# A change to a kernel

A Trainium2 kernel in raw Bass. Each change is traced through the code before it is run; then its result is given, and at the end why.

## The inputs

From the reference program:

~~~python
kernel_name = 'mk_vit_tower_cls_d1_tok_img768_r4_3d304e'
~~~

The reference program's inputs, by name, type and shape:

~~~text
x: float32 [128, 224, 224, 3]
cls_tok: float32 [1, 1, 192]
L0_tok_W: float32 [3840, 192]
L0_tok_b: float32 [192]
L0_attn_Wq: float32 [192, 192]
L0_attn_Wk: float32 [192, 192]
L0_attn_Wv: float32 [192, 192]
L0_attn_Wo: float32 [192, 192]
L0_attn_anchor_w: float32 [6, 32, 6]
L0_attn_anchors: float32 [6, 6]
L0_attn_lam: float32 [6]
L0_ffn_weight_t: int8 [192, 192]
L0_ffn_bias: float32 [192]
~~~

## The kernel

This version passes the check below. Parts that the changes do not touch are left out, as marked.

~~~python
from contextlib import ExitStack
import concourse.bass as bass
from concourse import mybir
F32 = mybir.dt.float32
F32R = mybir.dt.float32r
BF16 = mybir.dt.bfloat16
I8 = mybir.dt.int8
ALU = mybir.AluOpType
ACT = mybir.ActivationFunctionType
AX_X = mybir.AxisListType.X
B, IMG, CH = 128, 224, 3
PT = 16
G = IMG // PT
HR = PT // 2
D = 192
H, HD = 6, 32
HG = H // 2
NTOK = G * G + 1
# ... lines 19 to 24 stand in the diff
LN_EPS = 1e-5
SCALE = HD ** -0.5
ACT_INV = 50.0
EFF = 0.02 * 0.01
MAGIC = 12582912.0
GROUPS = 5
INTERIOR, LEFT, RIGHT = range(3)
Q, K, V, O = range(4)
class At:
# ... lines 34 to 38 left out
    def fixed(self):
# ... lines 40 to 48 left out
    def reuses(self, slots):
        return not self.fixed or self.n >= slots
    def count(self, per, more):
        return self.k * (self.mod * per) + (self.r * per + more)
    def landed(self, per):
        return (self.k + (self.r // self.mod + 1)) * per
    def before(self, per):
        return (self.k + self.r // self.mod) * per
def vit_block(nc, x, cls_tok, tok_w, tok_b, wq, wk, wv, wo, anchor_w, anchors, lam, ffn_w, ffn_b, out):
    h_dram = nc.dram_tensor("h_scratch", (B, TP, D), F32).ap()
    xn_dram = nc.dram_tensor("xn_scratch", (B, TP, D), F32).ap()
    x_rows = x.rearrange("b (t r) w c -> t b (r w c)", r=PT)
    with ExitStack() as ctx:
        def sb(name, shape, dt=F32, where=ctx):
            return where.enter_context(nc.sbuf_tensor(name, shape, dt))
        def sem(name):
# ... lines 65 to 72 stand in the diff
        with ExitStack() as tokens:
            build_tokens(nc, locals())
# ... lines 75 to 130 stand in the diff
                pool.wait_ge(zeroed, 1)
# ... lines 132 to 213 stand in the diff
    h_t = sb("h_t", [B, 2, G + 1, D], F32, tokens)
    xn_t = sb("xn_t", [B, G + 1, D], F32, tokens)
    low_sum = sb("low_sum", [B, 2, D], F32, tokens)
    stats = sb("stats", [B, 2, G + 1, 6], F32, tokens)
    ln = sb("ln", [B, 2, 8, G + 1], F32, tokens)
    reordered = sem("reordered")
    turned = sem("turned")
    hi_made = sem("hi_made")
    lo_made = sem("lo_made")
    embedded = sem("embedded")
    low_made = sem("low_made")
# ... lines 225 to 233 left out
    def rows(eng, step):
# ... lines 235 to 240 left out
            step(At(0, t, 2))
    def kept_rows(t, rh):
        return int(t.fixed and ((rh == 0 and t.n == 0) or (rh == 1 and t.n == G - 1)))
    LN_PER = 10
    with nc.Block() as block:
# ... lines 246 to 254 stand in the diff
        def _(pe):
            def embed(t, j):
                p = j % 2
                pe.wait_ge(hi_made, t.count(G, j + 1))
                pe.wait_ge(lo_made, t.count(G, j + 1))
                if not (t.fixed and t.n == 0 and j < 2):
                    pe.wait_ge(h_made, t.count(G, j - 1))
                col = LEFT if j == 0 else RIGHT if j == G - 1 else INTERIOR
                acc = token_bank(p)
                for c in range(6):
                    rh, ch = c // 3, c % 3
# ... lines 266 to 270 left out
                    if c == 5:
                        last = pe.matmul(acc[:, 0:2 * D], xt_hi[:, p, c, :], e.rearrange("p i d -> p (i d)"),
                                         start=False, stop=True)
                last.then_inc(embedded, 1)
            def step(t):
                for j in range(G):
# ... lines 277 to 280 left out
                    for c in range(6):
                        rh, ch = c // 3, c % 3
# ... lines 283 to 293 left out
        def _(act):
            def high_part(t, j):
                p = j % 2
                act.wait_ge(turned, t.count(G, j + 1))
                if not (t.fixed and t.n == 0 and j < 2):
                    act.wait_ge(embedded, t.count(G, j - 1))
                for rh in range(2):
                    last = nc.scalar.activation(xt_hi[:, p, 3 * rh:3 * rh + 3, :],
                                                turned_bank(p, rh)[:, 0:3 * B].rearrange("p (c b) -> p c b", b=B),
                                                ACT.Copy)
                last.then_inc(hi_made, 1)
            def step(t):
                act.wait_ge(x_landed[t.slot], t.landed(16))
                pix = x_t[:, t.slot, :].rearrange("b (r g c k) -> b g k r c", r=PT, g=G, c=PT)
                for j in range(G):
                    p = j % 2
                    if not (t.fixed and t.n == 0 and j < 2):
                        act.wait_ge(turned, t.count(G, j - 1))
                    for rh in range(2):
                        last = nc.scalar.activation(x_p[:, p, rh, :, :].rearrange("b k (r c) -> b k r c", c=PT),
                                                    pix[:, j, :, rh * HR:(rh + 1) * HR, :], ACT.Copy)
                    last.then_inc(reordered, 1)
                    if j > 0:
                        high_part(t, j - 1)
                    elif not (t.fixed and t.n == 0):
                        high_part(t.plus(-1), G - 1)
                if t.fixed and t.n == G - 1:
                    high_part(t, G - 1)
            rows(act, step)
# ... lines 323 to 370 left out
        def _(pool):
# ... lines 372 to 375 left out
            def step(t):
# ... lines 377 to 383 left out
                def link(ins):
                    at[0] += 1
                    ins.then_inc(ln_step, 1)
                    pool.wait_ge(ln_step, t.count(LN_PER, at[0]))
                    pool.sem_inc(passed, 1)
# ... lines 389 to 400 left out
                for j in range(T):
                    last = nc.gpsimd.tensor_scalar(xn_t[:, j, :], h_t[:, p, j, :], ln[:, p, 7, j:j + 1],
# ... lines 403 to 406 left out
                if first:
                    pool.dma_start(h_dram[:, 0, :], h_t[:, 0, G, :]).then_inc(cls_landed, 16)
                    pool.dma_start(xn_dram[:, 0, :], xn_t[:, G, :]).then_inc(xn_stored, 16)
                at_token = t.n * G + 1
                pool.dma_start(h_dram[:, bass.ds(at_token, G), :], h_t[:, p, 0:G, :]).then_inc(h_stored[p], 16)
                pool.dma_start(xn_dram[:, bass.ds(at_token, G), :], xn_t[:, 0:G, :]).then_inc(xn_stored, 16)
            rows(pool, step)
            pool.wait_ge(pads_stored, 32)
            pool.wait_ge(cls_landed, 32)
            for p in range(2):
# ... lines 417 to 432 stand in the diff
    k_lo = tile("k_lo", [DC, NS, 2, TP], F32R)
    q_st = tile("q_st", [ST + 2, NS, H, TP], F32R)
    k_st = tile("k_st", [ST + 2, NS, H, TP], F32R)
    vals = tile("vals", [TC, NS, 2, 2, HG * (OW + HD)])
    neg_max = tile("neg_max", [TC, NS, 2, H])
    max_parts = tile("max_parts", [TC, NS, 2, 2 * H], F32R)
    max_rows = tile("max_rows", [2 * H, NS, TP], F32R)
# ... lines 440 to 442 left out
    att = tile("att", [TC, NS, 2, D])
    a_hi = tile("a_hi", [DC, NS, 2, TP], F32R)
    a_lo = tile("a_lo", [DC, NS, 2, TP], F32R)
# ... lines 446 to 450 left out
    qx = tile("qx", [TC, NS, 2, D])
    qx_t = tile("qx_t", [DC, NS, 2, TP], BF16)
    y = tile("y", [TC, NS, 2, D])
    S_BANK, T_BANK, O_BANK, MISC = banks[0:2], banks[2:4], banks[4], banks[5:8]
    def wide(bank, parts):
        return bank[0:parts, 0:2 * TP].rearrange("p (a n) -> p a n", a=2)
    def rows(bank):
        return bank[0:TC, 0:2 * D].rearrange("p (a n) -> p a n", a=2)
    xn_landed = [sem(f"xn_landed{i}") for i in range(NS)]
# ... lines 460 to 463 left out
    consts = sem("consts")
    xt_done, qp_done, kp_done, vp_done, scored, mt_done = map(sem, (
        "xt_done", "qp_done", "kp_done", "vp_done", "scored", "mt_done"))
    st_done, av_done, back_done, at_done, op_done, qt_done, ff_done = map(sem, (
        "st_done", "av_done", "back_done", "at_done", "op_done", "qt_done", "ff_done"))
    xhi_done, qhi_done, khi_done, v_done, exp_done, mrow_done, ot_done, ahi_done, qxt_done = map(sem, (
        "xhi_done", "qhi_done", "khi_done", "v_done", "exp_done", "mrow_done", "ot_done", "ahi_done", "qxt_done"))
    xlo_done, qlo_done, klo_done, max_done, mpart_done, alo_done = map(sem, (
# ... lines 472 to 476 left out
    def images(eng, step):
        first, last = 2 * NS, B - 2 - NS
# ... lines 479 to 486 left out
    with nc.Block() as block:
        @block.sync
        def _(sp):
            def stack(n, dst, row, src):
                sp.dma_start(dst[row * HD:(row + 1) * HD, n.slot, :, :].bitcast(F32), src[:, n.slot, :, :].bitcast(F32))\
                    .then_inc(stacked[n.slot], 16)
# ... lines 493 to 500 stand in the diff
                    load_xn(d)
                if ahead.within(B):
                    load_xn(ahead)
                if b.within(B):
                    if b.reuses(NS):
                        sp.wait_ge(h1_done, b.count(1, 1 - NS))
                    sp.dma_start(h_in[:, b.slot, :, :], h_dram[b.n].rearrange("(c p) d -> p c d", p=TC))\
                        .then_inc(h_landed[b.slot], 16)
                if d.within(B):
                    if d.reuses(NS):
                        sp.wait_ge(st_done, d.count(H, H - H * NS))
# ... lines 512 to 521 left out
                if a.within(B):
                    sp.wait_ge(mrow_done, a.count(1, 1))
                    sp.dma_start(q_st[ST:ST + 2, a.slot, :, :].bitcast(F32), max_rows[:, a.slot, :].bitcast(F32)).then_inc(max_landed[a.slot], 16)
                if e.within(B):
                    sp.wait_ge(y_done, e.count(1, 1))
                    sp.dma_start(out[e.n, 0:TC, :], y[:, e.slot, 0, :]).then_inc(y_stored[e.slot], 16)
                    sp.dma_start(out[e.n, TC:NTOK, :], y[0:NTOK - TC, e.slot, 1, :]).then_inc(y_stored[e.slot], 16)
            images(sp, step)
            for n in range(B - NS, B):
                sp.wait_ge(y_stored[n % NS], 32 * (n // NS + 1))
        @block.tensor
        def _(pe):
# ... lines 534 to 564 stand in the diff
                    pe.wait_ge(stacked[n.slot], n.landed(96))
                if n.reuses(1) or h >= 2:
                    pe.wait_ge(max_done, n.count(H, h - 1))
                for c in range(2):
                    last = pe.matmul(S_BANK[h % 2][0:TC, c * TP:(c + 1) * TP],
                                     q_st[0:ST, n.slot, h, c * TC:(c + 1) * TC], k_st[0:ST, n.slot, h, :],
                                     start=True, stop=True)
                last.then_inc(scored, 1)
            def score_t(n, h):
                if h == 0:
                    pe.wait_ge(max_landed[n.slot], n.landed(16))
                if n.reuses(1) or h >= 2:
                    pe.wait_ge(exp_done, n.count(H, h - 1))
                for c in range(2):
                    last = pe.matmul(T_BANK[h % 2][0:TC, c * TP:(c + 1) * TP],
# ... lines 580 to 582 left out
            def attend(n, h):
# ... lines 584 to 589 left out
                for kc in range(2):
                    kk = TC if kc == 0 else NTOK - TC
                    last = pe.matmul(O_BANK[0:OW, g * TP:(g + 1) * TP],
# ... lines 593 to 595 left out
                last.then_inc(av_done, 1)
            def turn_back(n):
                pe.wait_ge(ot_done, n.count(1, 1))
                for c in range(2):
                    for g in range(2):
                        last = pe.transpose(O_BANK[0:TC, (2 * c + g) * OW:(2 * c + g + 1) * OW],
                                            o_t[:, n.slot, g, c * TC:(c + 1) * TC], ident[0:OW, 0:OW])
                last.then_inc(back_done, 1)
            def step(i):
# ... lines 605 to 615 stand in the diff
                if has_c:
                    turn_back(c)
                if has_b:
                    score_t(b, 0)
# ... lines 620 to 626 stand in the diff
                if has_c:
# ... lines 628 to 634 stand in the diff
                    attend(b, 0)
                if has_a:
                    score(a, 4)
                if has_d:
                    pe.wait_ge(xhi_done, d.count(1, 1))
                    pe.wait_ge(xlo_done, d.count(1, 1))
                    project_wide(MISC[0], d, Q).then_inc(qp_done, 1)
                if has_e:
# ... lines 643 to 649 stand in the diff
                    score(a, 5)
                if has_b:
                    attend(b, 1)
                    score_t(b, 3)
                if has_e:
                    pe.wait_ge(qxt_done, e.count(1, 1))
                    for cc in range(2):
                        for ic in range(2):
                            last = pe.matmul(MISC[1][0:TC, cc * D:(cc + 1) * D],
                                             qx_t[:, e.slot, ic, cc * TC:(cc + 1) * TC], ffn_w_bf[:, ic, :],
                                             start=ic == 0, stop=ic == 1)
                    last.then_inc(ff_done, 1)
                if has_d:
                    pe.wait_ge(qhi_done, d.count(1, 1))
                    pe.wait_ge(qlo_done, d.count(1, 1))
                    project_wide(MISC[0], d, K).then_inc(kp_done, 1)
# ... lines 666 to 672 stand in the diff
                    score_t(b, 5)
                if has_a:
                    pe.wait_ge(mpart_done, a.count(2, 2))
                    if has_c:
                        pe.wait_ge(h1_done, c.count(1, 1))
                    for cc in range(2):
                        last = pe.transpose(MISC[2][0:2 * H, cc * TC:(cc + 1) * TC],
                                            max_parts[:, a.slot, cc, :].bitcast(F32), ident[0:TC, 0:TC])
                    last.then_inc(mt_done, 1)
                if has_b:
# ... lines 683 to 689 stand in the diff
            def copy(dst, src, done, **affine):
                nc.scalar.activation(dst, src, ACT.Copy, **affine).then_inc(done, 1)
            def exps(n, h):
                act.wait_ge(st_done, n.count(H, h + 1))
                if n.reuses(1) or h >= NS:
                    act.wait_ge(av_done, n.count(H, h + 1 - NS))
                nc.scalar.activation(probs[:, h % NS, :, :], wide(T_BANK[h % 2], TC), ACT.Exp).then_inc(exp_done, 1)
            def step(i):
                d, a, b, c, e = (i.plus(j) for j in (2, 1, 0, -1, -2))
                has_d, has_a, has_b, has_c, has_e = (n.within(B) for n in (d, a, b, c, e))
                if has_c:
                    act.wait_ge(av_done, c.count(H, H))
                    if c.reuses(NS):
                        act.wait_ge(back_done, c.count(1, 1 - NS))
                    copy(o_t[:, c.slot, :, :], wide(O_BANK, OW), ot_done)
                if has_d:
# ... lines 706 to 712 stand in the diff
                    act.wait_ge(vp_done, a.count(1, 1))
                    if a.reuses(NS):
                        act.wait_ge(av_done, a.count(H, H - H * NS))
                    for cc in range(2):
                        last = nc.scalar.activation(
                            vals[:, a.slot, cc, :, :].rearrange("p g (j w) -> p g j w", j=HG)[:, :, :, 0:HD],
                            MISC[1][0:TC, cc * D:(cc + 1) * D].rearrange("p (g j d) -> p g j d", g=2, j=HG), ACT.Copy)
                    last.then_inc(v_done, 1)
# ... lines 721 to 753 left out
        def _(dve):
            def low_part(dst, bank, hi, done):
                nc.vector.tensor_tensor(dst, wide(bank, DC), hi.bitcast(F32), ALU.subtract).then_inc(done, 1)
            def maxima(n, h):
# ... lines 758 to 760 left out
                nc.vector.tensor_reduce(out=neg_max[:, n.slot, :, h], in_=wide(S_BANK[h % 2], TC)[:, :, 0:NTOK],
                                        axis=AX_X, op=ALU.max, negate=True).then_inc(max_done, 1)
            def step(i):
# ... lines 764 to 767 left out
                if has_c:
# ... lines 769 to 771 left out
                    nc.vector.reciprocal(inv, heads[:, :, HG * HD:OW]).then_inc(sum_done, 1)
                    dve.wait_ge(sum_done, c.count(1, 1))
                    if c.reuses(NS):
                        dve.wait_ge(at_done, c.count(1, 1 - NS))
                    nc.vector.tensor_tensor(att[:, c.slot, :, :].rearrange("p c (g j d) -> p (c g) j d", g=2, j=HG),
                                            heads[:, :, 0:HG * HD].rearrange("p q (j d) -> p q j d", j=HG),
                                            inv.unsqueeze(3).broadcast_to([TC, 4, HG, HD]),
                                            ALU.mult).then_inc(norm_done, 1)
                if has_a:
                    maxima(a, 1)
                if has_d:
# ... lines 783 to 789 stand in the diff
                    dve.wait_ge(ln2_step, e.count(LN2_PER, LN2_PER))
                    nc.vector.tensor_scalar(qx[:, e.slot, :, :], qx[:, e.slot, :, :], ACT_INV, MAGIC, ALU.mult,
                                            ALU.add).then_inc(quant_done, 1)
                if has_a:
# ... lines 794 to 829 left out
                if has_c:
# ... lines 831 to 834 left out
                    nc.vector.tensor_tensor(h1[:, c.slot, :, :], rows(MISC[2]), h_in[:, c.slot, :, :],
                                            ALU.add).then_inc(h1_done, 1)
                    dve.wait_ge(h1_done, c.count(1, 1))
                    for cc in range(2):
                        last = nc.vector.bn_stats(st2[:, c.slot, cc, :], h1[:, c.slot, cc, :])
                    last.then_inc(st2_done, 1)
            nc.vector.memset(vals[:], 0.0).then_inc(consts, 1)
            dve.wait_ge(consts, 1)
            for j in range(HG):
# ... lines 844 to 851 stand in the diff
            def step(i):
                c = i.plus(-1)
                if not c.within(B):
                    return
                pool.wait_ge(st2_done, c.count(1, 1))
                st = st2[:, c.slot, :, :]
                v = [ln2[:, c.slot, j, :] for j in range(9)]
                at = [0]
                def link(ins):
                    at[0] += 1
                    ins.then_inc(ln2_step, 1)
                    pool.wait_ge(ln2_step, c.count(LN2_PER, at[0]))
                    pool.sem_inc(passed, 1)
                link(nc.gpsimd.tensor_tensor(v[0], st[:, :, 1], st[:, :, 4], ALU.add))
                link(nc.gpsimd.tensor_tensor(v[1], st[:, :, 1], st[:, :, 4], ALU.subtract))
                link(nc.gpsimd.tensor_tensor(v[2], st[:, :, 2], st[:, :, 5], ALU.add))
                link(nc.gpsimd.tensor_tensor(v[3], v[1], v[1], ALU.mult))
                link(nc.gpsimd.tensor_scalar(v[4], v[2], 1.0 / D, LN_EPS, ALU.mult, ALU.add))
                link(nc.gpsimd.tensor_scalar(v[5], v[3], 0.25, 0.0, ALU.mult, ALU.add))
                link(nc.gpsimd.tensor_tensor(v[4], v[4], v[5], ALU.add))
                link(nc.gpsimd.tensor_tensor(v[6], v[4], minus_half[0:TC, 0:2], ALU.pow))
                link(nc.gpsimd.tensor_scalar(v[7], v[0], -0.5, 0.0, ALU.mult, ALU.add))
                if c.reuses(NS):
                    pool.wait_ge(qt_done, c.count(1, 1 - NS))
                    pool.sem_inc(passed, 1)
                for cc in range(2):
                    nc.gpsimd.tensor_scalar(qx[:, c.slot, cc, :], h1[:, c.slot, cc, :], v[7][:, cc:cc + 1],
                                            v[6][:, cc:cc + 1], ALU.add, ALU.mult).then_inc(ln2_step, 1)
                if c.reuses(NS):
                    pool.wait_ge(y_done, c.count(1, 1 - NS))
                nc.gpsimd.tensor_tensor(hb[:, c.slot, :, :], h1[:, c.slot, :, :],
                                        ffn_bias[:].unsqueeze(1).broadcast_to([TC, 2, D]), ALU.add).then_inc(hb_done, 1)
            images(pool, step)
# ... lines 885 to 906 left out
~~~

## The check

Each version is built for the chip and then run in the instruction-level simulator with its race detector on. The run must end, and the outputs must be finite and agree with the reference within bounds. A version can fail by a data race, a semaphore race, a deadlock, NaN or inf, wrong values, a read of memory that it has not written, or a refusal by the build. The simulator fills memory that was never written with NaN and refuses most reads of bytes that still belong to an earlier tile.

## Change 1, to the kernel above

~~~diff
--- before.py
+++ after.py
@@ -19,6 +19,9 @@
 TP = NTOK + 1
 TC = TP // 2
 DC = D // 2
+DA = 128
+DB = D - DA
+BIAS_LO = 96
 NF = HR * PT
 OW = HG * (HD + 1)
 EA = 6
@@ -65,8 +68,12 @@
             return ctx.enter_context(nc.semaphore(name))
         banks = [ctx.enter_context(nc.psum_tensor(f"bank{i}", [128, 512], F32)) for i in range(8)]
         ident = sb("ident", [128, 128])
-        w_hi = sb("w_hi", [DC + 1, 4, 2, D], F32R)
-        w_lo = sb("w_lo", [DC + 1, 4, 2, D], F32R)
+        wa_hi = sb("wa_hi", [DA, 3, D], F32R)
+        wa_lo = sb("wa_lo", [DA, 3, D], F32R)
+        wb = sb("wb", [2 * DB, 3, D], F32R)
+        wb_key = sb("wb_key", [BIAS_LO + 1, D], F32R)
+        wo_hi = sb("wo_hi", [DC, 2, D], F32R)
+        wo_lo = sb("wo_lo", [DC, 2, D], F32R)
         ffn_w_bf = sb("ffn_w_bf", [DC, 2, D], BF16)
         ffn_bias = sb("ffn_bias", [TC, D])
         minus_half = sb("minus_half", [128, 16])
@@ -75,56 +82,83 @@
         with ExitStack() as attention:
             build_attention(nc, locals())
 def build_tokens(nc, s):
-    (ctx, tokens, sb, sem, banks, ident, w_hi, w_lo, ffn_w_bf, ffn_bias, minus_half, h_dram, xn_dram, x_rows) = (
-        s[n] for n in ("ctx", "tokens", "sb", "sem", "banks", "ident", "w_hi", "w_lo", "ffn_w_bf", "ffn_bias",
-                       "minus_half", "h_dram", "xn_dram", "x_rows"))
+    (ctx, tokens, sb, sem, banks, ident, wa_hi, wa_lo, wb, wb_key, wo_hi, wo_lo, ffn_w_bf, ffn_bias, minus_half,
+     h_dram, xn_dram, x_rows) = (
+        s[n] for n in ("ctx", "tokens", "sb", "sem", "banks", "ident", "wa_hi", "wa_lo", "wb", "wb_key", "wo_hi",
+                       "wo_lo", "ffn_w_bf", "ffn_bias", "minus_half", "h_dram", "xn_dram", "x_rows"))
     e_t = sb("e_t", [NF, 2, 2, 3, CH, 2, D], F32R, tokens)
     x_t = sb("x_t", [B, 2, PT * IMG * CH], F32, tokens)
     tok_bias = sb("tok_bias", [B, D], F32, tokens)
     x_landed = [sem(f"x_landed{i}") for i in range(2)]
     w_landed = sem("w_landed")
     small_landed = sem("small_landed")
+    biases_landed = sem("biases_landed")
     cls_landed = sem("cls_landed")
     pads_stored = sem("pads_stored")
     zeroed = sem("zeroed")
     zeros_made = sem("zeros_made")
     ident_made = sem("ident_made")
+    masks_made = sem("masks_made")
+    crops_summed = sem("crops_summed")
+    full_made = sem("full_made")
+    high_copied = sem("high_copied")
+    edge_made = sem("edge_made")
+    edge_full = sem("edge_full")
+    edge_high = sem("edge_high")
+    w_high = sem("w_high")
+    bias_step = sem("bias_step")
     prep = sem("prep")
     passed = sem("passed")
     w_turned = sem("w_turned")
-    w_copied = sem("w_copied")
     with ExitStack() as setup:
         raw = sb("raw", [NF, 2, GROUPS, CH * D], F32, setup)
-        w_raw = sb("w_raw", [DC, 4, 2, D], F32, setup)
-        w_f32 = sb("w_f32", [DC + 1, 4, 2, D], F32, setup)
+        w_raw = sb("w_raw", [DC, 4, 2, DA + 2 * DB], F32, setup)
         ffn_raw = sb("ffn_raw", [DC, 2, D], I8, setup)
-        aw_row = sb("aw_row", [DC + 1, H, HD, EA], F32, setup)
-        an_row = sb("an_row", [DC + 1, H, EA], F32, setup)
-        lam_row = sb("lam_row", [DC + 1, H], F32, setup)
-        kb_row = sb("kb_row", [DC + 1, H, HD], F32, setup)
+        aw_row = sb("aw_row", [DB + 1, H, HD, EA], F32, setup)
+        an_row = sb("an_row", [DB + 1, H, EA], F32, setup)
+        lam_row = sb("lam_row", [DB + 1, H], F32, setup)
+        kb_row = sb("kb_row", [DB + 1, H, HD], F32, setup)
         m_right = sb("m_right", [NF, 1], F32, setup)
         m_left = sb("m_left", [NF, 1], F32, setup)
-        sums = sb("sums", [NF, 4, CH * D], F32, setup)
-        ef = sb("ef", [NF, CH * D], F32, setup)
+        assert B == NF
+        space = x_t[:, 1, 0:17 * CH * D].rearrange("p (j n) -> p j n", n=CH * D)
+        sums, edge_sum, edge = space[:, 0:4, :], space[:, 4:8, :], space[:, 8:11, :]
+        full = space[:, 11:17, :].rearrange("p (s j) n -> p s j n", s=2)
+        SETS = ((0, 0), (0, 1), (1, 0))
+        EDGE = (1, 1)
+        bias = slice(DB, DB + 1)
+        def parts(rh, part, col):
+            return (e_t[:, rh, part, col, :, i, :] for i in range(2))
+        def colours(ap):
+            return ap.rearrange("p (c d) -> p c d", c=CH)
+        def by_group(ap):
+            return ap.rearrange("p (j g d) -> p g d j", g=2, d=HD)
+        def grouped(ap):
+            return ap.rearrange("p (g d j) -> p g d j", g=2, d=HD)
+        def weight(i, chunk, dst, p0, p1):
+            src = banks[i][p0:p1, chunk * D:(chunk + 1) * D]
+            dst = dst[p0:p1, i, :]
+            return (src, dst) if i == V else (by_group(src), grouped(dst))
         with nc.Block() as block:
             @block.sync
             def _(sp):
+                def load(dst, src, landed=small_landed):
+                    sp.dma_start(dst, src).then_inc(landed, 16)
                 sp.dma_start(raw[:, :, :, :].rearrange("p a g n -> p a (g n)"),
                              s["tok_w"].rearrange("(a p g) d -> p a (g d)", a=2, p=NF)).then_inc(w_landed, 16)
                 for i, w in enumerate(("wq", "wk", "wv", "wo")):
-                    sp.dma_start(w_raw[:, i, :, :], s[w].rearrange("(a p) n -> p a n", p=DC)).then_inc(small_landed, 16)
-                sp.dma_start(ffn_raw[:].bitcast(mybir.dt.int32), s["ffn_w"].rearrange("(a p) n -> p a n", p=DC)).then_inc(small_landed, 16)
-                sp.dma_start(aw_row[DC:DC + 1], s["anchor_w"].rearrange("h d e -> (h d e)").rearrange(
-                    "(o n) -> o n", o=1)).then_inc(small_landed, 16)
-                sp.dma_start(an_row[DC:DC + 1], s["anchors"].rearrange("h e -> (h e)").rearrange(
-                    "(o n) -> o n", o=1)).then_inc(small_landed, 16)
-                sp.dma_start(lam_row[DC:DC + 1], s["lam"].rearrange("(o n) -> o n", o=1)).then_inc(small_landed, 16)
-                sp.dma_start(tok_bias[:], s["tok_b"].rearrange("(o n) -> o n", o=1).broadcast_to([B, D]))\
-                    .then_inc(small_landed, 16)
-                sp.dma_start(ffn_bias[:], s["ffn_b"].rearrange("(o n) -> o n", o=1).broadcast_to([TC, D]))\
-                    .then_inc(small_landed, 16)
-                for i in range(2):
-                    sp.dma_start(x_t[:, i, :], x_rows[i]).then_inc(x_landed[i], 16)
+                    by_half = s[w].rearrange("(a p) n -> p a n", p=DC)
+                    load(w_raw[:, i, :, 0:D], by_half)
+                    if i != O:
+                        load(w_raw[:, i, :, D:DA + 2 * DB], by_half[:, :, DA:D])
+                load(aw_row[bias], s["anchor_w"].rearrange("h d e -> (h d e)").rearrange("(o n) -> o n", o=1))
+                load(an_row[bias], s["anchors"].rearrange("h e -> (h e)").rearrange("(o n) -> o n", o=1))
+                load(lam_row[bias], s["lam"].rearrange("(o n) -> o n", o=1))
+                load(ffn_raw[:].bitcast(mybir.dt.int32), s["ffn_w"].rearrange("(a p) n -> p a n", p=DC))
+                sp.dma_start(x_t[:, 0, :], x_rows[0]).then_inc(x_landed[0], 16)
+                load(tok_bias[:], s["tok_b"].rearrange("(o n) -> o n", o=1).broadcast_to([B, D]), biases_landed)
+                load(ffn_bias[:], s["ffn_b"].rearrange("(o n) -> o n", o=1).broadcast_to([TC, D]), biases_landed)
+                sp.wait_ge(biases_landed, 32)
             @block.gpsimd
             def _(pool):
                 pool.memset(ident[:], 0.0).then_inc(zeroed, 1)
@@ -132,82 +166,139 @@
                 pool.affine_select(out=ident[:], in_=ident[:], compare_op=ALU.not_equal, fill=1.0, base=0,
                                    pattern=[[-1, 128]], channel_multiplier=1).then_inc(ident_made, 1)
                 pool.memset(minus_half[:], -0.5).then_inc(ident_made, 1)
+                rh, part = EDGE
+                w = [raw[:, rh, g, :] for g in range(GROUPS)]
+                pool.wait_ge(w_landed, 16)
+                pool.wait_ge(masks_made, 2)
+                nc.gpsimd.tensor_tensor(edge_sum[:, 0, :], w[0], w[2], ALU.add).then_inc(edge_made, 1)
+                nc.gpsimd.tensor_tensor(edge_sum[:, 1, :], w[0], w[4], ALU.add).then_inc(edge_made, 1)
+                nc.gpsimd.tensor_scalar(edge_sum[:, 2, :], w[4], m_left[:, 0:1], None, ALU.mult).then_inc(edge_made, 1)
+                nc.gpsimd.tensor_scalar(edge_sum[:, 3, :], w[2], m_right[:, 0:1], None, ALU.mult).then_inc(edge_made, 1)
+                pool.wait_ge(edge_made, 4)
+                for col, (a, b) in ((INTERIOR, (edge_sum[:, 0, :], w[4])),
+                                    (LEFT, (edge_sum[:, 0, :], edge_sum[:, 2, :])),
+                                    (RIGHT, (edge_sum[:, 1, :], edge_sum[:, 3, :]))):
+                    nc.gpsimd.tensor_tensor(edge[:, col, :], a, b, ALU.add).then_inc(edge_full, 1)
+                pool.wait_ge(small_landed, 16 * (7 + 4))
+                nc.gpsimd.tensor_tensor(aw_row[bias], aw_row[bias],
+                                        an_row[bias].unsqueeze(2).broadcast_to([1, H, HD, EA]), ALU.mult)\
+                    .then_inc(bias_step, 1)
+                for col in range(3):
+                    hi, lo = parts(rh, part, col)
+                    pool.wait_ge(edge_high, col + 1)
+                    nc.gpsimd.tensor_tensor(lo, colours(edge[:, col, :]), hi.bitcast(F32), ALU.subtract)\
+                        .then_inc(edge_made, 1)
             @block.tensor
             def _(pe):
                 pe.wait_ge(ident_made, 2)
-                pe.wait_ge(small_landed, 160)
+                pe.wait_ge(small_landed, 16 * (7 + 4))
                 for i in range(4):
                     for ic in range(2):
                         for oc in range(2):
-                            last = pe.transpose(banks[i][0:DC, ic * D + oc * DC:ic * D + (oc + 1) * DC],
-                                                w_raw[:, i, oc, ic * DC:(ic + 1) * DC], ident[0:DC, 0:DC])
+                            rows = slice(ic * DA, (ic + 1) * DA) if i != O else slice(ic * DC, (ic + 1) * DC)
+                            last = pe.transpose(banks[i][0:DA if i != O else DC, ic * D + oc * DC:ic * D + (oc + 1) * DC],
+                                                w_raw[:, i, oc, rows], ident[0:DC, 0:DC])
                 last.then_inc(w_turned, 1)
+            @block.scalar
+            def _(act):
+                def high(src, dst, done, **scale):
+                    nc.scalar.activation(dst, src, ACT.Copy, **scale).then_inc(done, 1)
+                def high_parts(n):
+                    for col in range(3):
+                        act.wait_ge(full_made, 3 * n + col + 1)
+                        hi, lo = parts(*SETS[n], col)
+                        high(colours(full[:, n % 2, col, :]), hi, high_copied)
+                act.wait_ge(small_landed, 16 * (7 + 4))
+                high(ffn_raw[:], ffn_w_bf[:], w_high)
+                act.wait_ge(w_turned, 1)
+                for i in (Q, K, V):
+                    scale = {"scale": SCALE} if i == K else {}
+                    for chunk, dst in enumerate((wa_hi, wb)):
+                        high(*weight(i, chunk, dst, 0, DA), w_high, **scale)
+                high(banks[O][0:DC, 0:2 * D].rearrange("p (a n) -> p a n", a=2), wo_hi[:], w_high)
+                high_parts(0)
+                high_parts(1)
+                for col in range(3):
+                    act.wait_ge(edge_full, col + 1)
+                    hi, lo = parts(*EDGE, col)
+                    high(colours(edge[:, col, :]), hi, edge_high)
+                high_parts(2)
             @block.vector
             def _(dve):
-                done = [0]
-                def link(ins):
-                    done[0] += 1
-                    ins.then_inc(prep, 1)
-                    dve.wait_ge(prep, done[0])
                 dve.wait_ge(ident_made, 2)
                 diag = ident[:, :].rearrange("p (a b) -> p a b", b=PT)
-                link(nc.vector.tensor_reduce(out=m_right[:], in_=diag[:, :, 0:HR], axis=mybir.AxisListType.XY, op=ALU.add))
-                link(nc.vector.tensor_reduce(out=m_left[:], in_=diag[:, :, HR:PT], axis=mybir.AxisListType.XY, op=ALU.add))
+                for mask, cols in ((m_right, slice(0, HR)), (m_left, slice(HR, PT))):
+                    nc.vector.tensor_reduce(out=mask[:], in_=diag[:, :, cols], axis=mybir.AxisListType.XY,
+                                            op=ALU.add).then_inc(masks_made, 1)
+                dve.wait_ge(masks_made, 2)
                 dve.wait_ge(w_landed, 16)
-                for rh in range(2):
-                    for part in range(2):
-                        kept = (1, 2), (3, 4)
-                        if part:
-                            kept = ((1,), (3,)) if rh == 0 else ((2,), (4,))
-                        w = [raw[:, rh, g, :] for g in range(GROUPS)]
-                        ow0, ow8 = w[kept[0][0]], w[kept[1][0]]
-                        if not part:
-                            link(nc.vector.tensor_tensor(sums[:, 0, :], w[1], w[2], ALU.add))
-                            link(nc.vector.tensor_tensor(sums[:, 1, :], w[3], w[4], ALU.add))
-                            ow0, ow8 = sums[:, 0, :], sums[:, 1, :]
-                        link(nc.vector.tensor_tensor(sums[:, 2, :], w[0], ow0, ALU.add))
-                        link(nc.vector.tensor_tensor(sums[:, 3, :], w[0], ow8, ALU.add))
-                        for col in (INTERIOR, LEFT, RIGHT):
-                            if col == INTERIOR:
-                                link(nc.vector.tensor_tensor(ef[:], sums[:, 2, :], ow8, ALU.add))
-                            elif col == LEFT:
-                                link(nc.vector.scalar_tensor_tensor(out=ef[:], in0=ow8, scalar=m_left[:, 0:1],
-                                                                    in1=sums[:, 2, :], op0=ALU.mult, op1=ALU.add))
-                            else:
-                                link(nc.vector.scalar_tensor_tensor(out=ef[:], in0=ow0, scalar=m_right[:, 0:1],
-                                                                    in1=sums[:, 3, :], op0=ALU.mult, op1=ALU.add))
-                            full = ef[:].rearrange("p (c d) -> p c d", c=CH)
-                            hi, lo = (e_t[:, rh, part, col, :, i, :] for i in range(2))
-                            link(nc.vector.tensor_copy(hi, full))
-                            link(nc.vector.tensor_tensor(lo, full, hi.bitcast(F32), ALU.subtract))
-                dve.wait_ge(small_landed, 160)
-                link(nc.vector.tensor_copy(ffn_w_bf[:], ffn_raw[:]))
-                link(nc.vector.tensor_tensor(aw_row[DC:DC + 1], aw_row[DC:DC + 1],
-                                             an_row[DC:DC + 1].unsqueeze(2).broadcast_to([1, H, HD, EA]), ALU.mult))
-                link(nc.vector.tensor_reduce(out=kb_row[DC:DC + 1], in_=aw_row[DC:DC + 1], axis=AX_X, op=ALU.add))
-                link(nc.vector.tensor_tensor(kb_row[DC:DC + 1], kb_row[DC:DC + 1],
-                                             lam_row[DC:DC + 1].unsqueeze(2).broadcast_to([1, H, HD]), ALU.mult))
-                def by_group(ap):
-                    return ap.rearrange("p (j g d) -> p g d j", g=2, d=HD)
-                def grouped(ap):
-                    return ap.rearrange("p (g d j) -> p g d j", g=2, d=HD)
-                link(nc.vector.tensor_copy(grouped(w_f32[DC:DC + 1, K, 0, :]),
-                                           by_group(kb_row[DC:DC + 1].rearrange("p h d -> p (h d)"))))
-                dve.wait_ge(w_turned, 1)
-                for i in range(4):
-                    for ic in range(2):
-                        src = banks[i][0:DC, ic * D:(ic + 1) * D]
-                        dst = w_f32[0:DC, i, ic, :]
-                        if i == Q:
-                            link(nc.vector.tensor_copy(grouped(dst), by_group(src)))
-                        elif i == K:
-                            link(nc.vector.tensor_scalar(grouped(dst), by_group(src), SCALE, None, ALU.mult))
-                        else:
-                            link(nc.vector.tensor_copy(dst, src))
-                for hi, lo, f in ((w_hi[0:DC], w_lo[0:DC], w_f32[0:DC]),
-                                  (w_hi[DC:DC + 1, K, 0, :], w_lo[DC:DC + 1, K, 0, :], w_f32[DC:DC + 1, K, 0, :])):
-                    link(nc.vector.tensor_copy(hi, f))
-                    link(nc.vector.tensor_tensor(lo, f, hi.bitcast(F32), ALU.subtract))
+                def complete(n, summed):
+                    def add(j, a, b):
+                        nc.vector.tensor_tensor(total[j], a, b, ALU.add).then_inc(crops_summed, 1)
+                    rh, part = SETS[n]
+                    w = [raw[:, rh, g, :] for g in range(GROUPS)]
+                    total = [sums[:, j, :] for j in range(4)]
+                    left_kept, right_kept = w[1], w[3]
+                    if n:
+                        dve.wait_ge(full_made, 3 * n)
+                    if not part:
+                        add(0, w[1], w[2])
+                        add(1, w[3], w[4])
+                        summed += 2
+                        dve.wait_ge(crops_summed, summed)
+                        left_kept, right_kept = total[0], total[1]
+                    add(2, w[0], left_kept)
+                    add(3, w[0], right_kept)
+                    summed += 2
+                    dve.wait_ge(crops_summed, summed)
+                    out = [full[:, n % 2, col, :] for col in range(3)]
+                    nc.vector.tensor_tensor(out[INTERIOR], total[2], right_kept, ALU.add).then_inc(full_made, 1)
+                    nc.vector.scalar_tensor_tensor(out=out[LEFT], in0=right_kept, scalar=m_left[:, 0:1],
+                                                   in1=total[2], op0=ALU.mult, op1=ALU.add).then_inc(full_made, 1)
+                    nc.vector.scalar_tensor_tensor(out=out[RIGHT], in0=left_kept, scalar=m_right[:, 0:1],
+                                                   in1=total[3], op0=ALU.mult, op1=ALU.add).then_inc(full_made, 1)
+                    return summed
+                def low_parts(n):
+                    for col in range(3):
+                        dve.wait_ge(high_copied, 3 * n + col + 1)
+                        hi, lo = parts(*SETS[n], col)
+                        nc.vector.tensor_tensor(lo, colours(full[:, n % 2, col, :]), hi.bitcast(F32),
+                                                ALU.subtract).then_inc(prep, 1)
+                def low(dst, src, hi, i):
+                    if i == K:
+                        ins = nc.vector.scalar_tensor_tensor(out=dst, in0=src, scalar=SCALE, in1=hi.bitcast(F32),
+                                                             op0=ALU.mult, op1=ALU.subtract)
+                    else:
+                        ins = nc.vector.tensor_tensor(dst, src, hi.bitcast(F32), ALU.subtract)
+                    ins.then_inc(prep, 1)
+                summed = complete(0, 0)
+                summed = complete(1, summed)
+                low_parts(0)
+                dve.wait_ge(prep, 3)
+                dve.wait_ge(w_high, 8)
+                for i in (Q, K, V):
+                    src, hi = weight(i, 0, wa_hi, 0, DA)
+                    low(weight(i, 0, wa_lo, 0, DA)[1], src, hi, i)
+                    src, hi = weight(i, 1, wb, DB, 2 * DB)
+                    low(hi, src, hi, i)
+                low(wo_lo[:], banks[O][0:DC, 0:2 * D].rearrange("p (a n) -> p a n", a=2), wo_hi[:], O)
+                nc.vector.tensor_copy(wb_key[0:DB, :], wb[0:DB, K, :].bitcast(F32)).then_inc(prep, 1)
+                summed = complete(2, summed)
+                low_parts(1)
+                nc.vector.memset(wb_key[DB:BIAS_LO, :].bitcast(F32), 0.0).then_inc(prep, 1)
+                dve.wait_ge(bias_step, 1)
+                nc.vector.tensor_reduce(out=kb_row[bias], in_=aw_row[bias], axis=AX_X, op=ALU.add).then_inc(bias_step, 1)
+                dve.wait_ge(bias_step, 2)
+                nc.vector.tensor_tensor(kb_row[bias], kb_row[bias], lam_row[bias].unsqueeze(2).broadcast_to([1, H, HD]),
+                                        ALU.mult).then_inc(bias_step, 1)
+                low_parts(2)
+                dve.wait_ge(bias_step, 3)
+                dve.wait_ge(prep, 3 + 7 + 1 + 3 + 1 + 3)
+                key_bias = by_group(kb_row[bias].rearrange("p h d -> p (h d)"))
+                nc.vector.tensor_copy(grouped(wb_key[bias, :]), key_bias).then_inc(bias_step, 1)
+                dve.wait_ge(bias_step, 4)
+                nc.vector.tensor_tensor(grouped(wb_key[BIAS_LO:BIAS_LO + 1, :]), key_bias,
+                                        grouped(wb_key[bias, :]).bitcast(F32), ALU.subtract).then_inc(bias_step, 1)
     x_p = sb("x_p", [B, 2, 2, CH, NF], F32, tokens)
     xt_hi = sb("xt_hi", [NF, 2, 6, B], F32R, tokens)
     xt_lo = sb("xt_lo", [NF, 2, 6, B], F32R, tokens)
@@ -246,9 +337,10 @@
         @block.sync
         def _(sp):
             def step(t):
-                if t.fixed and t.n < 2:
+                if t.fixed and t.n == 0:
                     return
-                sp.wait_ge(reordered, t.count(G, -G))
+                if t.reuses(2):
+                    sp.wait_ge(reordered, t.count(G, -G))
                 sp.dma_start(x_t[:, t.slot, :], x_rows[t.n]).then_inc(x_landed[t.slot], 16)
             rows(sp, step)
         @block.tensor
@@ -417,16 +509,17 @@
                 pool.wait_ge(h_stored[p], 16 * G // 2)
             pool.wait_ge(xn_stored, 16 * (G + 1))
 def build_attention(nc, s):
-    (ctx, attention, sb, sem, banks, ident, w_hi, w_lo, ffn_w_bf, ffn_bias, minus_half, h_dram, xn_dram, out) = (
-        s[n] for n in ("ctx", "attention", "sb", "sem", "banks", "ident", "w_hi", "w_lo", "ffn_w_bf", "ffn_bias",
-                       "minus_half", "h_dram", "xn_dram", "out"))
+    (ctx, attention, sb, sem, banks, ident, wa_hi, wa_lo, wb, wb_key, wo_hi, wo_lo, ffn_w_bf, ffn_bias, minus_half,
+     h_dram, xn_dram, out) = (
+        s[n] for n in ("ctx", "attention", "sb", "sem", "banks", "ident", "wa_hi", "wa_lo", "wb", "wb_key", "wo_hi",
+                       "wo_lo", "ffn_w_bf", "ffn_bias", "minus_half", "h_dram", "xn_dram", "out"))
     NS = 3
     ST = 3 * HD
     def tile(name, shape, dt=F32):
         return sb(name, shape, dt, attention)
-    xn_in = tile("xn_in", [TC, NS, 2, D])
-    x_hi = tile("x_hi", [DC + 1, NS, 2, TP], F32R)
-    x_lo = tile("x_lo", [DC + 1, NS, 2, TP], F32R)
+    xn_in = tile("xn_in", [TC, NS, 2, DA + 2 * DB])
+    x_hi = tile("x_hi", [DA, NS, 2, TP], F32R)
+    x_lo = tile("x_lo", [DA, NS, 2, TP], F32R)
     q_hi = tile("q_hi", [DC, NS, 2, TP], F32R)
     q_lo = tile("q_lo", [DC, NS, 2, TP], F32R)
     k_hi = tile("k_hi", [DC, NS, 2, TP], F32R)
@@ -493,8 +586,9 @@
             def load_xn(n):
                 if n.reuses(NS):
                     sp.wait_ge(xt_done, n.count(1, 1 - NS))
-                sp.dma_start(xn_in[:, n.slot, :, :], xn_dram[n.n].rearrange("(c p) d -> p c d", p=TC))\
-                    .then_inc(xn_landed[n.slot], 16)
+                by_chunk = xn_dram[n.n].rearrange("(c p) d -> p c d", p=TC)
+                sp.dma_start(xn_in[:, n.slot, :, 0:D], by_chunk).then_inc(xn_landed[n.slot], 16)
+                sp.dma_start(xn_in[:, n.slot, :, D:DA + 2 * DB], by_chunk[:, :, DA:D]).then_inc(xn_landed[n.slot], 16)
             def step(i):
                 d, a, b, e, ahead = i.plus(2), i.plus(1), i, i.plus(-2), i.plus(3)
                 if i.fixed and i.n == -2:
@@ -534,31 +628,39 @@
             def turn(bank, src, n, width):
                 for ic in range(2):
                     for c in range(2):
-                        last = pe.transpose(bank[0:DC, ic * TP + c * TC:ic * TP + (c + 1) * TC],
-                                            src[:, n.slot, c, ic * DC:(ic + 1) * DC], ident[0:TC, 0:TC])
+                        last = pe.transpose(bank[0:width, ic * TP + c * TC:ic * TP + (c + 1) * TC],
+                                            src[:, n.slot, c, ic * width:(ic + 1) * width], ident[0:TC, 0:TC])
                 return last
+            def products(n, w, out_cols, tokens):
+                rest = wb_key[:, out_cols] if w == K else wb[0:DB, w, out_cols]
+                kk = BIAS_LO + 1 if w == K else DB
+                xa_hi, xa_lo = x_hi[:, n.slot, 0, tokens], x_lo[:, n.slot, 0, tokens]
+                return ((wa_hi[:, w, out_cols], xa_hi), (wa_lo[:, w, out_cols], xa_hi),
+                        (wa_hi[:, w, out_cols], xa_lo), (wb[:, w, out_cols], x_hi[:, n.slot, 1, tokens]),
+                        (rest, x_lo[0:kk, n.slot, 1, tokens]))
             def project_wide(bank, n, w):
                 for g in range(2):
-                    acc = bank[0:DC, g * TP:(g + 1) * TP]
-                    for ic in range(2):
-                        kk = DC + 1 if w == K and ic == 0 else DC
-                        cols = slice(g * DC, (g + 1) * DC)
-                        hi, lo = w_hi[0:kk, w, ic, cols], w_lo[0:kk, w, ic, cols]
-                        xh, xl = x_hi[0:kk, n.slot, ic, :], x_lo[0:kk, n.slot, ic, :]
-                        pe.matmul(acc, hi, xh, start=ic == 0, stop=False)
-                        pe.matmul(acc, lo, xh, start=False, stop=False)
-                        last = pe.matmul(acc, hi, xl, start=False, stop=ic == 1)
+                    pairs = products(n, w, slice(g * DC, (g + 1) * DC), slice(0, TP))
+                    for i, (weights, inputs) in enumerate(pairs):
+                        last = pe.matmul(bank[0:DC, g * TP:(g + 1) * TP], weights, inputs, start=i == 0,
+                                         stop=i == len(pairs) - 1)
                 return last
-            def project_rows(bank, n, w, hi_t, lo_t):
+            def project_values(bank, n):
+                for c in range(2):
+                    pairs = products(n, V, slice(0, D), slice(c * TC, (c + 1) * TC))
+                    for i, (weights, inputs) in enumerate(pairs):
+                        last = pe.matmul(bank[0:TC, c * D:(c + 1) * D], inputs, weights, start=i == 0,
+                                         stop=i == len(pairs) - 1)
+                return last
+            def project_output(bank, n):
                 for c in range(2):
                     acc = bank[0:TC, c * D:(c + 1) * D]
                     for ic in range(2):
-                        hi, lo = w_hi[0:DC, w, ic, :], w_lo[0:DC, w, ic, :]
-                        xh = hi_t[0:DC, n.slot, ic, c * TC:(c + 1) * TC]
-                        xl = lo_t[0:DC, n.slot, ic, c * TC:(c + 1) * TC]
-                        pe.matmul(acc, xh, hi, start=ic == 0, stop=False)
-                        pe.matmul(acc, xh, lo, start=False, stop=False)
-                        last = pe.matmul(acc, xl, hi, start=False, stop=ic == 1)
+                        hi = a_hi[:, n.slot, ic, c * TC:(c + 1) * TC]
+                        lo = a_lo[:, n.slot, ic, c * TC:(c + 1) * TC]
+                        pe.matmul(acc, hi, wo_hi[:, ic, :], start=ic == 0, stop=False)
+                        pe.matmul(acc, hi, wo_lo[:, ic, :], start=False, stop=False)
+                        last = pe.matmul(acc, lo, wo_hi[:, ic, :], start=False, stop=ic == 1)
                 return last
             def score(n, h):
                 if h == 0:
@@ -605,11 +707,11 @@
                 d, a, b, c, e = (i.plus(j) for j in (2, 1, 0, -1, -2))
                 has_d, has_a, has_b, has_c, has_e = (n.within(B) for n in (d, a, b, c, e))
                 if has_d:
-                    pe.wait_ge(xn_landed[d.slot], d.landed(16))
+                    pe.wait_ge(xn_landed[d.slot], d.landed(32))
                     if d.reuses(1):
                         pe.wait_ge(khi_done, d.count(1, 0))
                         pe.wait_ge(klo_done, d.count(1, 0))
-                    turn(MISC[0], xn_in, d, D).then_inc(xt_done, 1)
+                    turn(MISC[0], xn_in, d, DA).then_inc(xt_done, 1)
                 if has_a:
                     score(a, 0)
                     score(a, 1)
@@ -620,7 +722,7 @@
                 if has_a:
                     if e.plus(-1).within(B):
                         pe.wait_ge(y_done, e.count(1, 0))
-                    project_rows(MISC[1], a, V, x_hi, x_lo).then_inc(vp_done, 1)
+                    project_values(MISC[1], a).then_inc(vp_done, 1)
                     score(a, 2)
                 if has_b:
                     score_t(b, 1)
@@ -628,7 +730,7 @@
                     pe.wait_ge(norm_done, c.count(1, 1))
                     if has_b:
                         pe.wait_ge(mrow_done, b.count(1, 1))
-                    turn(MISC[2], att, c, D).then_inc(at_done, 1)
+                    turn(MISC[2], att, c, DC).then_inc(at_done, 1)
                 if has_a:
                     score(a, 3)
                 if has_b:
@@ -643,7 +745,7 @@
                     pe.wait_ge(quant_done, e.count(2, 2))
                     if has_a:
                         pe.wait_ge(v_done, a.count(1, 1))
-                    turn(MISC[1], qx, e, D).then_inc(qt_done, 1)
+                    turn(MISC[1], qx, e, DC).then_inc(qt_done, 1)
                 if has_b:
                     score_t(b, 2)
                 if has_a:
@@ -666,7 +768,7 @@
                 if has_c:
                     pe.wait_ge(ahi_done, c.count(1, 1))
                     pe.wait_ge(alo_done, c.count(1, 1))
-                    project_rows(MISC[2], c, O, a_hi, a_lo).then_inc(op_done, 1)
+                    project_output(MISC[2], c).then_inc(op_done, 1)
                 if has_b:
                     score_t(b, 4)
                     attend(b, 2)
@@ -683,7 +785,7 @@
                     attend(b, 3)
                     attend(b, 4)
                     attend(b, 5)
-            pe.wait_ge(consts, 7)
+            pe.wait_ge(consts, 6)
             images(pe, step)
         @block.scalar
         def _(act):
@@ -706,7 +808,7 @@
                     act.wait_ge(xt_done, d.count(1, 1))
                     if d.reuses(NS):
                         act.wait_ge(vp_done, d.count(1, 1 - NS))
-                    copy(x_hi[0:DC, d.slot, :, :], wide(MISC[0], DC), xhi_done)
+                    copy(x_hi[:, d.slot, :, :], wide(MISC[0], DA), xhi_done)
                 if has_b:
                     exps(b, 0)
                 if has_a:
@@ -783,7 +885,10 @@
                     dve.wait_ge(xhi_done, d.count(1, 1))
                     if d.reuses(NS):
                         dve.wait_ge(vp_done, d.count(1, 1 - NS))
-                    low_part(x_lo[0:DC, d.slot, :, :], MISC[0], x_hi[0:DC, d.slot, :, :], xlo_done)
+                    for ic, rows_in in enumerate((DA, DB)):
+                        last = nc.vector.tensor_tensor(x_lo[0:rows_in, d.slot, ic, :], wide(MISC[0], rows_in)[:, ic, :],
+                                                       x_hi[0:rows_in, d.slot, ic, :].bitcast(F32), ALU.subtract)
+                    last.then_inc(xlo_done, 1)
                 if has_a:
                     maxima(a, 2)
                 if has_e:
@@ -844,8 +949,7 @@
                 col = j * OW + HG * HD + j
                 nc.vector.memset(vals[:, :, :, :, col:col + 1], 1.0).then_inc(consts, 1)
             nc.vector.memset(k_st[ST:ST + 2, :, :, :].bitcast(F32), 1.0).then_inc(consts, 1)
-            nc.vector.memset(x_hi[DC:DC + 1, :, :, :].bitcast(F32), 1.0).then_inc(consts, 1)
-            nc.vector.memset(x_lo[DC:DC + 1, :, :, :].bitcast(F32), 0.0).then_inc(consts, 1)
+            nc.vector.memset(x_lo[DB:BIAS_LO + 1, :, 1, :].bitcast(F32), 1.0).then_inc(consts, 1)
             images(dve, step)
         @block.gpsimd
         def _(pool):
~~~

### Trace

1. Hunks in order.
- Constants: `DA`=128, `DB`=64, `BIAS_LO`=96.
- Weight tiles: `wa_hi`, `wa_lo`, `wb` [128,3,192], `wb_key` [97,192], `wo_hi`, `wo_lo` [96,2,192], all F32R.
- Setup: new semaphores; `w_raw` 256 wide; bias rows at partition 64; `sums`, `edge_sum`, `edge`, `full` alias `x_t[:, 1]`; SP loads 11 DMAs on `small_landed`, 2 on `biases_landed`, only `x_t[:, 0]`.
- Setup compute: spread over Pool (edge set, `aw_row`), PE (banks 0-3), ACT (high parts), DVE (low parts, `wb_key`).
- Token SP: row 1 is now loaded in this block.
- Attention: `xn_in` 256 wide, two DMAs per `xn_landed` slot; `x_hi`, `x_lo` 128 partitions; five-matmul `products`; `landed(32)`; `consts` 6; `x_lo` memset on partitions 64..96.

2. Setup counts.
- `small_landed`: 4 + 3 weight loads, then `aw_row`, `an_row`, `lam_row`, `ffn_raw` = 11 DMAs = 176. Every wait is `16 * (7 + 4)` = 176, the full total.
- `w_high`: 1 + 3×2 + 1 = 8, matching `dve.wait_ge(w_high, 8)`; it also carries `w_turned` and `small_landed` to DVE, which covers `lam_row`.
- `prep`: `low_parts(0)` 3, `low` 7, copy 1, `low_parts(1)` 3, memset 1, `low_parts(2)` 3 = 18, the printed sum.
- `crops_summed`: 2, 4, 6, 8, each the total issued so far.
- `bias_step`: Pool gives 1; DVE increments only after `wait_ge(bias_step, 1)`, then 2, 3, 4 in turn. Each wait has one way to be met.
- `edge_made` 4 is waited before the three later increments are issued.

3. Does setup deadlock? ACT: `high_parts(0)` needs `full_made` 1..3, `high_parts(1)` 4..6; DVE issues `complete(0)` and `complete(1)` without waiting on ACT. `complete(2)` follows `w_high` 8, which ACT reaches before any `high_parts`. ACT's edge loop needs `edge_full`, which needs only `w_landed` and `masks_made`. `high_parts(2)` needs `full_made` 7..9, given before `low_parts(1)`. No cycle forms.

4. Reuse in `space`. 17×576 = 9792 ≤ 16×224×3 = 10752; ranges 0:4, 4:8, 8:11, 11:17 are disjoint. `complete(2)` rewrites `full[:, 0]`: ACT's reads are covered by `high_copied` 3 in `low_parts(0)`, DVE's by `wait_ge(prep, 3)`. `sums` is rewritten after `wait_ge(full_made, 3 * n)`. Sets (0,1) and (1,0): part 1 with rh 0 keeps `w[1]`, `w[3]` as before; part 0 takes `total[0]`, `total[1]`. EDGE keeps `w[2]`, `w[4]`: INTERIOR w0+w2+w4, LEFT w0+w2+m_left·w4, RIGHT w0+w4+m_right·w2, equal to the old formulas.

5. `wb`. ACT writes all 128 partitions. DVE `low(hi, src, hi, i)` overwrites 64..127 in place from bank partitions 64..127. The `wb_key[0:DB]` copy reads `wb[0:DB, K]`, disjoint from that write and ordered by `w_high` 8. PSUM banks 0-3: ACT's reads end before `w_high` 8, so DVE never shares a bank with it. Bank columns 0:384 are all written by the transposes (ic·192 + oc·96).

6. `wb_key` coverage. Rows 0..63 from the copy, 64..95 zeroed, row 64 rewritten after `prep` 18, row 96 written after `bias_step` 4. All 97 rows have a writer. The last instruction reads both SBUF inputs at partition 64 and writes at partition 96; the inputs share a quadrant, as the Trainium skill's "VectorE: DVE Perf Modes" requires, and both starts are multiples of 32. A one-partition write to another quadrant is new and stays a modest build risk.

7. F32R producers. `wb_key` rows 64..95 come from a memset through `.bitcast(F32)`; the Trainium skill does not say whether the build objects, so this remains open. The values 0.0 and 1.0 are exact either way.

8. Block boundaries. The load of `x_t[:, 1]` for t=1 has no wait (`reuses(2)` is false for n=1) and overwrites `space`. Its order after setup rests on the end of `nc.Block()`; setup tiles are freed and `e_t` is consumed across that same boundary with no printed wait, and `x_p` takes over setup's bytes, so the kernel's structure needs that barrier. `x_t[:, 0]` is waited by `x_landed[0]` = `landed(16)` = 16. For t=1: k=0, r=1, landed = 16, one DMA. t=2 waits `reordered` ≥ 28−14 = 14, the end of row 0. The definition of `fixed` and `rows` is left out. The removed `small_landed` 160 wait covered the biases; `sp.wait_ge(biases_landed, 32)` replaces it.

9. Attention loads. `xn_landed[slot]` gains 32 per image; `d.landed(32)` is 32 for d=0..2, 64 for d=3, 32×43 for d=127 (slot 1). The next DMA on a slot waits `xt_done` ≥ n−2, which follows PE's wait, so the count cannot be filled early. The two DMAs write columns 0:192 and 192:256, disjoint.

10. `turn` at width 128. `src[:, slot, c, 128:256]` holds features 128..191 twice; input [99,128] gives output [128,99] at columns up to 396 ≤ 512. `wide(MISC[0], DA)` reads only bytes just written. Projections then write `bank[0:96]` with `start=i == 0`; group g=0 ends before g=1 starts, so clearing the written-bits harms no open group.

11. Products. Pairs 1-3 give hi·hi + lo·hi + hi·lo over features 0..127. Pair 4: `wb` rows 0..63 (hi) and 64..127 (lo) against duplicated `x_hi`, giving hi·hi + lo·hi for 128..191. Pair 5: `wb[0:64]` against `x_lo[0:64]`; for K, 97 rows: hi·lo, plus bias hi×1, zeros×1, bias lo×1. The weight transposes put input feature on partitions with the same duplication (`by_half[:, :, DA:D]`). The bias stays unscaled, as in the old copy. The low part of K computes src·SCALE − hi; any rounding difference from ACT is absorbed there.

12. `x_lo` writers. Chunk 0: 128 rows; chunk 1: rows 0..63 per image, rows 64..96 by the memset, for all slots. Rows 97..127 of chunk 1 are never read, since `kk` ≤ 97. The memset starts at partition 64 and spans 33 partitions, inside the upper half. `consts`: 1 + 3 + 1 + 1 = 6; the old total 7 had two memsets here, so it agrees provided nothing in the omitted lines differs.

13. The split low part. `xlo_done` rides on the second of two DVE instructions; the Trainium skill's "PSUM — Partial Sum Buffer" gives VectorE's queue as strict FIFO, and the outputs are disjoint. Both follow `xhi_done`, so ACT has left `MISC[0]`. `project_values(a)` reads `x_hi`, `x_lo` written a step earlier, already waited at the Q projection; overwrites wait `vp_done`.

14. Space per partition. Weights: 3×2304 + 768 + 2×1536 = 10752 B against 12288 B. `xn_in` grows 3×2×64×4 = 1536 B, so attention is level. Setup gains 2048 B in `w_raw` and drops `w_f32`, `sums`, `ef`.

15. Weighing. No certain fault was found. The possible ones, in order met: a build refusal over the cross-quadrant write or the 33-partition memset (steps 6, 7, 12), then a race in setup. The riskiest new access is the rewrite of `full[:, 0]` in `complete(2)`, closed by `dve.wait_ge(prep, 3)` with `high_copied` 3; next is the row-1 load over `space`, which rests on the block end. The forecast is a pass.

Verdict before the run: it passes the check (chance of passing: 66 in 100).

### Result

The version failed with a data race.

~~~text
RaceCondition: Serialization hazard (Pool instruction with Q7 core 4 reading SBUF partitions 64-79 then Pool instruction with Q7 core 0 reading SBUF partitions 64-79): the earlier instruction is Pool instruction #15 and engine Pool is only synchronized with Pool instructions through #12 when the current instruction issues; two Q7 cores both reading, or both writing, the same 16 SBUF partitions at the same time can corrupt data and hang the Pool engine (seen on trn2 hardware). Make the Pool engine wait for the earlier instruction's completion before it issues the current one.
Earlier instruction:
I-85 :  PL TensorTensor out=[dt.float32@x_t_set+16512:[[21504, 128], [1, 576]]] in=[dt.float32@x_t_set+13632:[[21504, 128], [1, 576]], dt.float32@x_t_set+14784:[[21504, 128], [1, 576]]] op=AluOpType.add  update:S[edge_full]++1
Current instruction:
I-87 :  PL TensorTensor wait:S[small_landed]>=176 out=[dt.float32@aw_row_set+73728:[[1152, 1], [1, 1152]]] in=[dt.float32@aw_row_set+73728:[[1152, 1], [1, 1152]], dt.float32@an_row_set+2304:[[36, 1], [6, 6], [0, 32], [1, 6]]] op=AluOpType.mult  update:S[bias_step]++1
~~~

## Trying a fix

The message pairs Pool #15 (I-85, the last `edge_full` add, over 128 partitions) with I-87, the `aw_row` multiply. Q7 cores are counted from the operand's start partition: core 4 serves partitions 64-79 of the add, but core 0 serves partition 64 of the multiply, because `bias` starts at `DB` = 64. The last wait on Pool's own work is `edge_made` >= 4, so Pool is synchronized only through #12; the three adds, #13 to #15, are not waited for. `small_landed` counts only loads. The change set this off by moving the product to Pool between full-height instructions. A wait for `edge_full` 3 is needed before it. The mirror slip follows: the first `lo` subtract uses core 4 on partitions 64-79, and `edge_high` says nothing of the multiply. So `bias_step` 1 must be waited for too.

~~~diff
--- before.py
+++ after.py
@@ -180,8 +180,10 @@
                                     (RIGHT, (edge_sum[:, 1, :], edge_sum[:, 3, :]))):
                     nc.gpsimd.tensor_tensor(edge[:, col, :], a, b, ALU.add).then_inc(edge_full, 1)
+                pool.wait_ge(edge_full, 3)
                 pool.wait_ge(small_landed, 16 * (7 + 4))
                 nc.gpsimd.tensor_tensor(aw_row[bias], aw_row[bias],
                                         an_row[bias].unsqueeze(2).broadcast_to([1, H, HD, EA]), ALU.mult)\
                     .then_inc(bias_step, 1)
+                pool.wait_ge(bias_step, 1)
                 for col in range(3):
                     hi, lo = parts(rh, part, col)
~~~

Both waits count increments that Pool has already issued: three on `edge_full`, one on `bias_step`. Neither can deadlock. DVE raises `bias_step` further only after its own wait for 1, so those increments follow the one that Pool's wait counts and cannot race. No space or total changes. The remaining printed Pool compute starts at partition 0. The risk is a second fault later, at the partition 96 write, the block boundary or the attention loads; a pass is more likely. Chance of passing: 77 in 100.

The patched version passed the check.

The run confirms that the two waits together satisfy the checker; the patched version was not run on a chip. They cure the fault by real ordering on Pool and give up only the overlap between the one-partition multiply and its full-height neighbours. All of the change stays in place. No run tested either wait alone, so the need for `pool.wait_ge(bias_step, 1)` rests on reading the code.

## Why change 1 failed

The rule comes from the message: two Q7 cores must not both read, or both write, the same 16 SBUF partitions at once. The Trainium skill's "GPSIMD Engine Reference" adds that consecutive Pool instructions are no barrier between cores. Before the change this multiply ran on VectorE under `link`, so it had no Pool neighbours.

On trn2 such a meeting has been seen to corrupt data and hang the engine, as the message says; whether the cores meet depends on timing.

The trace in hindsight. No step visited the Pool queue instruction by instruction. Step 1 listed "Pool (edge set, `aw_row`)" and bias rows at partition 64, and step 2 then only counted: "`bias_step`: Pool gives 1". A readable check was left out: which Pool wait covers the Pool instruction just before. Step 15's "No certain fault was found" followed from the omission. That step did list "a race in setup", but it put the riskiest access at `full[:, 0]`, whose waits stand unchanged in the patched version.

Step 2's "`crops_summed`: 2, 4, 6, 8" is short: `complete(2)` has part 0 and also waits at 10, which is harmless. The other counts of step 2 hold. The build risks of steps 6, 7 and 12 stand unchanged in the patched version, so they do not fail the check.

To carry over. When two Pool compute instructions start at different partitions, work out which Q7 core serves each group of 16 partitions in each of them. Where different cores would both read, or both write, one group, check that Pool waits for the earlier instruction's completion before it issues the later one. Disjoint tensors and a wait on DMAs did not satisfy the checker here.
